# A change to a kernel

A Trainium2 kernel in Tile for eight cores. Each change is traced through the code before it is run; then its result is given, and at the end why.

## The inputs

From the reference program:

~~~python
kernel_name = 'mk_adaln_d1_jaxref_r8_69dcf3'
~~~

The reference program's inputs, by name, type and shape, before any split over the cores:

~~~text
L0_attn_x: bfloat16 [8, 512, 128]
L0_attn_Wq: bfloat16 [128, 128]
L0_attn_Wk: bfloat16 [128, 128]
L0_attn_Wv: bfloat16 [128, 128]
L0_attn_Wo: bfloat16 [128, 128]
L0_attn_Wg1: bfloat16 [128, 8]
L0_attn_Wg2: bfloat16 [8, 128]
L0_attn_ln_w: bfloat16 [128]
L0_attn_ln_b: bfloat16 [128]
L0_ffn_ln1_w: bfloat16 [128]
L0_ffn_ln1_b: bfloat16 [128]
L0_ffn_w_qkv: bfloat16 [128, 384]
L0_ffn_w_proj: bfloat16 [128, 128]
L0_ffn_ln2_w: bfloat16 [128]
L0_ffn_ln2_b: bfloat16 [128]
L0_ffn_gate_w: bfloat16 [128, 8]
L0_ffn_gate_b: bfloat16 [8]
L0_ffn_w1: bfloat16 [8, 128, 512]
L0_ffn_w2: bfloat16 [8, 512, 128]
L0_c: bfloat16 [8, 128]
L0_wmod: bfloat16 [128, 768]
~~~

## The kernel

This version passes the check below.

~~~python
import numpy as np
import concourse.bass as bass
import concourse.tile as tile
from concourse import mybir
F32 = mybir.dt.float32
F16 = mybir.dt.float16
BF16 = mybir.dt.bfloat16
U32 = mybir.dt.uint32
A = mybir.AluOpType
AF = mybir.ActivationFunctionType
PSUM = bass.MemoryType.PSUM
SHIFT = 36.0
def input_shard_spec():
    m = ("core_a", "core_b", "hbm")
    return {"L0_attn_x": (m, None, None), "L0_c": (m, None)}
def _consts():
    d = np.arange(128) % 8
    inv = 1.0 / 10000.0 ** (np.arange(0, 8, 2) / 8.0)
    ang = np.arange(512)[None, :] * inv[d % 4][:, None]
    cos, sin = np.cos(ang), np.sin(ang)
    ident = np.eye(128)
    rot = np.zeros((128, 128))
    for m in range(128):
        if m % 8 < 4:
            rot[m + 4, m] = -1.0
        else:
            rot[m - 4, m] = 1.0
    dmask = 0.125 * ((np.arange(128) % 64)[:, None] <= np.arange(64)[None, :])
    h = np.arange(128) // 8
    bd = 0.125 * (h[:, None] == h[None, :])
    cen = ident - 1.0 / 128.0
    parts = [("ident", ident), ("rot", rot), ("dmask", dmask), ("bd", bd), ("cen", cen),
             ("mask4", (h[:, None] % 4) == np.arange(4)[None, :])]
    for b in range(4):
        parts += [(f"cos{b}", cos[:, 128 * b:128 * b + 128]), (f"sin{b}", sin[:, 128 * b:128 * b + 128])]
    off, cols, arr = {}, 0, []
    for n, p in parts:
        off[n] = (cols, cols + p.shape[1])
        cols += p.shape[1]
        arr.append(np.asarray(p, np.float64))
    c16 = np.concatenate(arr, 1).astype(np.float16)
    klo = -((np.arange(128) % 16) >= 8).astype(np.float32)[:, None]
    iota = np.broadcast_to(np.arange(8, dtype=np.float32), (128, 8))
    c32 = np.ascontiguousarray(np.concatenate([ident.astype(np.float32), klo, iota], 1))
    sel = np.zeros((8, 8, 128), np.float16)
    for e in range(8):
        sel[e, e, :] = 1.0
    return c16, off, c32, sel.reshape(8, 1024)
class _Op:
    def __init__(self, eng, fn, name, args, kw):
        self.eng, self.fn, self.name, self.args, self.kw = eng, fn, name, args, kw
        self._aps = self._keys = None
    def aps(self):
        if self._aps is None:
            self._aps = self._find()
        return self._aps
    def _find(self):
        kw = dict(self.kw)
        a = list(self.args)
        if self.name == "send":
            return a[0], [a[1]]
        out = kw.pop("out") if "out" in kw else a.pop(0)
        return out, [x for x in a + list(kw.values()) if isinstance(x, bass.AP)]
    def mode(self):
        return (self.kw["lhsT"].shape[0], self.kw["lhsT"].shape[1] <= 64) if self.name == "matmul" and self.kw["lhsT"].shape[0] in (32, 64) else None
    def cost(self):
        o, ins = self.aps()
        size = lambda x: int(np.prod(x.shape[1:]))
        n = size(o)
        ps = any(x.space == PSUM for x in [o] + ins)
        scal = sum(1 for x in ins[1:] if size(x) == 1)
        if self.eng == "T":
            if self.name == "transpose":
                return 0.22 if ins[0].dtype == F32 else 0.108
            r = self.kw["rhs"]
            c = max(0.028, size(r) / 1200.0)
            if self.kw["lhsT"].shape[0] <= 32 and size(r) >= 256:
                c *= 0.65
            return c * 2 if r.dtype == F32 else c
        if self.eng == "A":
            return ((61 if ps else 112) + n) / 1200.0 + 0.093 * scal
        if self.name == "send":
            return 0.15
        if self.eng == "P":
            if self.name == "tensor_tensor":
                return (0.505 if A.pow in self.args else 0.13) if n == 1 else (100 + 2.4 * n) / 1000.0
            return (90 + 1.1 * n) / 1000.0
        if self.name == "reciprocal":
            return 0.07 + 0.0061 * n
        if self.name in ("bn_stats", "max", "max_index", "tensor_reduce"):
            n = size(ins[0])
        half = all(x.dtype in (F16, BF16) for x in [o] + ins if size(x) > 1)
        if not ps and half and self.name == "tensor_tensor":
            n = n / 2
        elif not ps and self.name in ("tensor_copy", "tensor_scalar") and not scal:
            n = n / (4 if half else 2)
        return (65 + n) / 960.0 + (0.03 * scal if not ps else 0.05 * scal)
class _Rec:
    def __init__(self, eng, obj):
        self._e, self._o = eng, obj
    def __getattr__(self, name):
        fn = getattr(self._o, name)
        return lambda *a, **k: _Op(self._e, fn, name, a, k)
class _Alloc:
    def __init__(self, specs, pair=False):
        self.specs, self.pair = specs, pair
class _Sched:
    def __init__(self, tc, step, ps, allowed):
        self.tc, self.step, self.ps, self.allowed = tc, step, ps, allowed
        self.psname = ps[:].tensor.name
        self.ready, self.free = {}, {"T": 0.0, "A": 0.0, "P": 0.0, "V": 0.0}
        self.left, self.rel = [0] * 8, [0.0] * 8
        self.prev, self.mode = {}, None
        self.nosync = mybir.DependencyInfo(mybir.DependencyClass.NoSync, mybir.DependencyReason.DATA)
    def keys(self, ap):
        n = ap.tensor.name
        if n != self.psname:
            return [n]
        row = ap.ap[0][0]
        b = (ap.offset % row) // (row // 8)
        return [b, b + 1] if len(ap.ap) == 3 and ap.ap[1][0] == row // 8 and ap.ap[1][1] == 2 else [b]
    def banks(self, it, t):
        ok = [b for b in self.allowed(it.pair) if self.left[b] <= 0]
        if it.pair:
            c = [b for b in (0, 2, 4) if b in ok and b + 1 in ok]
            if not c:
                return None
            b = min(c, key=lambda b: (max(t, self.rel[b], self.rel[b + 1]), b))
            return max(self.rel[b], self.rel[b + 1]), [b, b + 1]
        if len(ok) < len(it.specs):
            return None
        pick = sorted(ok, key=lambda b: (max(t, self.rel[b]), -b))[:len(it.specs)]
        return max(self.rel[b] for b in pick), pick
    def start(self, ln):
        it = ln["it"]
        if callable(it):
            return ln["t"] if it() else None
        if isinstance(it, _Alloc):
            t = 0.0 if it.pair else ln["t"]
            r = self.banks(it, t)
            if r is None:
                return None
            ln["pick"] = r[1]
            return max(t, r[0])
        t = self.free[it.eng]
        if it._keys is None:
            o, ins = it.aps()
            it._keys = self.keys(o), [k for x in ins for k in self.keys(x)]
        okeys, ikeys = it._keys
        if True:
            for k in ikeys:
                r = self.ready.get(k)
                if r:
                    t = max(t, r[0] + (0.0 if r[1] == it.eng == "T" else 0.2 if r[1] == "T" else 0.11))
        if it.eng == "T" and it.mode() != self.mode:
            t += 0.1
        for k in okeys:
            if type(k) is int:
                t = max(t, self.ready[k][0] + 0.1 if self.ready[k][1] == "alloc" else 0.0)
        return t
    def view(self, bank, spec):
        shape, dt = spec[0], spec[1]
        n = int(np.prod(shape[1:]))
        v = self.ps[0:shape[0], bank, :]
        v = (v if dt == F32 else v.bitcast(dt))[:, 0:n]
        return v.rearrange("p (a b) -> p a b", b=shape[2]) if len(shape) == 3 else v
    def emit(self, ln, s):
        it = ln["it"]
        if callable(it):
            return None
        if isinstance(it, _Alloc):
            for b in ln["pick"]:
                self.left[b], self.rel[b], self.ready[b] = 0, s, (s, "alloc")
            if it.pair:
                b = ln["pick"][0]
                self.left[b] = self.left[b + 1] = it.specs[0][2]
                return self.ps[:, b:b + 2, :]
            val = []
            for b, spec in zip(ln["pick"], it.specs):
                self.left[b] = spec[2]
                val.append(self.view(b, spec))
            return val[0] if len(val) == 1 else val
        o, ins = it.aps()
        f = s + it.cost()
        if it.eng == "T":
            self.mode = it.mode()
        self.log.append((s, f, it.eng, o.tensor.name, ln["p"], s - self.free[it.eng]))
        self.free[it.eng] = f
        val = it.fn(*it.args, **it.kw)
        self.pin(it.eng, val.ins)
        for k in self.keys(o):
            self.ready[k] = (f, it.eng)
        for x in ins:
            for k in self.keys(x):
                if type(k) is int:
                    self.left[k] -= 1
                    self.rel[k] = max(self.rel[k], f)
        ln["t"] = f + (0.2 if it.eng == "T" else 0.11)
        return val
    def pin(self, eng, i):
        if eng in self.prev:
            self.tc.add_manual_dep(i, self.prev[eng], self.nosync, reason="engine order")
        self.prev[eng] = i.name
    def run(self, lanes):
        L = []
        for prio, t, g in lanes:
            L.append({"p": prio, "t": t, "g": g, "it": next(g)})
        while L:
            best = None
            for ln in L:
                s = self.start(ln)
                if s is not None:
                    k = (s + self.step * ln["p"], ln["p"])
                    if best is None or k < best[0]:
                        best = (k, s, ln)
            if best is None:
                raise RuntimeError("lanes stuck: " + str([(x["p"], getattr(x["it"], "specs", x["it"])) for x in L]))
            _, s, ln = best
            try:
                ln["it"] = ln["g"].send(self.emit(ln, s))
            except StopIteration:
                L.remove(ln)
    log = []
def kernel(tc, ins, outs):
    nc = tc.nc
    SINGLES = (1, 2, 3, 4, 5, 6)
    STEP = 0.02
    PRIO = [0, 0.1, 4.3, 4, 0, 0, 4.4, 1.5, 0, 5.1, 9.8, 7.7, 6.3, 2.5, 20]
    out = outs[0]
    c16_np, off, c32_np, sel_np = _consts()
    c16_d = nc.inline_tensor(c16_np, name="c16tab")
    c32_d = nc.inline_tensor(c32_np, name="c32tab")
    sel_d = nc.inline_tensor(sel_np, name="seltab")
    G = lambda k: ins["L0_" + k]
    T, C, V, P = _Rec("T", nc.tensor), _Rec("A", nc.scalar), _Rec("V", nc.vector), _Rec("P", nc.gpsimd)
    from contextlib import ExitStack
    with ExitStack() as es:
        pool = lambda n, b, **kw: es.enter_context(tc.tile_pool(name=n, bufs=b, **kw))
        cp = pool("const", 1)
        sb = pool("work", 4)
        ap_ = pool("pexp", 8)
        keep = pool("keep", 1)
        psum = pool("psum", 1, space=PSUM)
        flag = set()
        def allowed(pair):
            if pair:
                return range(7)
            return range(7) if "q3" not in flag or "exps" in flag else SINGLES
        ps = psum.tile([128, 8, 512], F32, name="ps")
        sch = _Sched(tc, STEP, ps, allowed)
        M = lambda shape, dt, name, n=1: _Alloc([(shape, dt, n)])
        M2 = lambda *sp: _Alloc([(s, d, n) for s, d, _, n in sp])
        B = lambda name: _Alloc([([128, 2, 512], F32, 1)], True)
        S = lambda shape, dt, name: sb.tile(shape, dt, tag=name, name=name)
        def const(shape, dt, name, t=None):
            tl = cp.tile(shape, dt, name=name)
            if t is not None:
                sch.ready[tl[:].tensor.name] = (t, "D")
            return tl
        na, nb = off["cos0"][0], off["cos1"][0]
        X0 = const([128, 128], BF16, "X0", 2.1)
        XR = const([128, 3, 128], BF16, "XR", 5.0)
        XS = [X0[:]] + [XR[:, b, :] for b in range(3)]
        c16 = const([128, nb], F16, "c16", 3.7)
        c16r = const([128, c16_np.shape[1] - nb], F16, "c16r", 9.0)
        c32 = const([128, c32_np.shape[1]], F32, "c32", 6.0)
        wma = const([128, 256], BF16, "wma", 2.9)
        wmb = const([128, 512], BF16, "wmb", 6.4)
        crow = const([1, 128], BF16, "crow", 2.6)
        rows = const([8, 128], BF16, "rows", 9.0)
        wqk = const([128, 256], BF16, "wqk", 4.1)
        wv = const([128, 128], BF16, "wv", 4.6)
        wg1 = const([128, 8], BF16, "wg1", 5.2)
        wg = const([128, 128], F16, "wg")
        wg2 = const([8, 128], BF16, "wg2", 5.4)
        wo = const([128, 128], BF16, "wo", 6.8)
        wqkv2 = const([128, 384], BF16, "wqkv2", 9.5)
        wproj = const([128, 128], BF16, "wproj", 10.5)
        gw = const([128, 8], BF16, "gw", 10.7)
        gbias = const([1, 8], BF16, "gbias", 10.9)
        sel = const([8, 8, 128], F16, "sel", 11.0)
        W1 = const([128, 8, 512], BF16, "W1", 15.0)
        W2 = const([128, 8, 4, 128], BF16, "W2", 18.0)
        warm = cp.tile([128, 1], F32, name="warm")
        nc.vector.memset(warm[:], 0.0)
        nc.scalar.activation(warm[:], warm[:], AF.Tanh)
        q = nc.sync.dma_start
        q(out=X0[:], in_=G("attn_x")[0, 0:128, :])
        nc.scalar.dma_start(out=crow[:], in_=G("c")[0:1, :])
        q(out=wma[:], in_=G("wmod")[:, 0:256])
        q(out=c16[:], in_=c16_d[:, 0:nb])
        q(out=wqk[:, 0:128], in_=G("attn_Wq")[:, :])
        q(out=wqk[:, 128:256], in_=G("attn_Wk")[:, :])
        q(out=wv[:], in_=G("attn_Wv")[:, :])
        q(out=XR[:], in_=G("attn_x")[0, 128:512, :].rearrange("(b p) d -> p b d", p=128))
        q(out=wg1[:], in_=G("attn_Wg1")[:, :])
        q(out=wg2[:], in_=G("attn_Wg2")[:, :])
        q(out=wmb[:], in_=G("wmod")[:, 256:768])
        q(out=c32[:], in_=c32_d[:, :])
        q(out=wo[:], in_=G("attn_Wo")[:, :])
        nc.vector.memset(rows[:], 0.0)
        for i, n in enumerate(["attn_ln_w", "attn_ln_b", "ffn_ln1_w", "ffn_ln1_b", "ffn_ln2_w", "ffn_ln2_b"]):
            q(out=rows[i:i + 1, :], in_=G(n)[:].unsqueeze(0))
        q(out=wqkv2[:], in_=G("ffn_w_qkv")[:, :])
        q(out=c16r[:], in_=c16_d[:, nb:])
        q(out=wproj[:], in_=G("ffn_w_proj")[:, :])
        q(out=gw[:], in_=G("ffn_gate_w")[:, :])
        q(out=gbias[:], in_=G("ffn_gate_b")[:].unsqueeze(0))
        q(out=sel[:].rearrange("k e p -> k (e p)"), in_=sel_d[:, :])
        q(out=W1[:], in_=G("ffn_w1")[:, :, :].rearrange("e d h -> d e h"))
        q(out=W2[:], in_=G("ffn_w2")[:, :, :].rearrange("e (c p) d -> p e c d", c=4))
        K = lambda n: c16[:, off[n][0]:off[n][1]]
        def rope(b):
            if b == 0:
                return c16[:, na:na + 256]
            return c16r[:, 256 * (b - 1):256 * b]
        ident32 = c32[:, 0:128]
        klo = c32[:, 128:129]
        iota8 = c32[:, 129:137]
        ident16 = K("ident")
        mhalf = cp.tile([128, 1], F32, name="mhalf")
        nc.vector.memset(mhalf[:], -0.5)
        shiftc = cp.tile([128, 1], F32, name="shiftc")
        nc.vector.memset(shiftc[:], -SHIFT)
        ones1 = cp.tile([1, 128], BF16, name="ones1")
        nc.vector.memset(ones1[:], 1.0)
        per = lambda shape, dt, n: [keep.tile(shape, dt, name=f"{n}_{b}") for b in range(4)]
        X1, H2, XP = per([128, 128], F32, "X1"), per([128, 128], F32, "H2"), per([128, 128], F32, "XP")
        mask4 = cp.tile([128, 4, 128], F16, name="mask4")
        modc = cp.tile([128, 2], F32, name="modc")
        sbb = cp.tile([128, 128], F32, name="sbb")
        cbb = cp.tile([128, 128], F32, name="cbb")
        gab = cp.tile([128, 2, 128], F32, name="gab")
        gbb = gab[:, 1, :]
        cols = cp.tile([128, 8], F32, name="cols")
        wc = cp.tile([128, 128], F16, name="wc")
        wp = cp.tile([128, 6, 128], BF16, name="wp")
        gw32 = cp.tile([128, 8], F32, name="gw32")
        sc = cp.tile([128, 128], F16, name="sc")
        has = lambda *k: (lambda: all(x in flag for x in k))
        def setup_mod():
            tcr = cp.tile([1, 128], F32, name="tcr")
            yield C.activation(tcr[:], crow[:], AF.Tanh, scale=0.5)
            srow = cp.tile([1, 128], F16, name="srow")
            yield V.scalar_tensor_tensor(srow[:], tcr[:], 1.0, crow[:], A.add, A.mult)
            scp = yield M([128, 128], F32, "scp")
            yield T.matmul(scp[:], lhsT=srow[:], rhs=ones1[:], start=True, stop=True)
            yield V.tensor_scalar(sc[:], scp[:], 0.5, None, A.mult)
            modc_p = yield M([128, 2], F32, "modc_p", 2)
            for j in range(2):
                yield T.matmul(modc_p[:, j:j + 1], lhsT=wma[:, 128 * j:128 * (j + 1)], rhs=sc[:, 0:1], start=True, stop=True)
            yield V.tensor_copy(modc[:, 0:1], modc_p[:, 0:1])
            yield V.tensor_scalar(modc[:, 1:2], modc_p[:, 1:2], 1.0, None, A.add)
            flag.add("modc")
        def setup_gate():
            yield has("p1_0")
            idb = cp.tile([128, 128], BF16, name="idb")
            yield V.tensor_copy(idb[:], ident16)
            wg1p = yield M([8, 128], BF16, "wg1p")
            yield T.transpose(wg1p[:], wg1[:], idb[:])
            wg1T = cp.tile([8, 128], BF16, name="wg1T")
            yield C.copy(wg1T[:], wg1p[:])
            wgp = yield M([128, 128], F32, "wgp")
            yield T.matmul(wgp[:], lhsT=wg1T[:], rhs=wg2[:], start=True, stop=True)
            yield C.copy(wg[:], wgp[:])
            flag.add("wg")
            colp = yield M([128, 8], BF16, "colp")
            yield T.transpose(colp[:], rows[:], idb[0:8, 0:8])
            yield C.copy(cols[:], colp[:])
            flag.add("cols")
        def setup_rest():
            yield has("p1_0")
            modb_p = yield M([128, 4, 128], F32, "modb_p")
            yield T.matmul(modb_p[:], lhsT=sc[:], rhs=wmb[:], start=True, stop=True)
            modb = cp.tile([128, 4, 128], F32, name="modb")
            yield C.copy(modb[:], modb_p[:])
            gv = modb[:].rearrange("p (u v) d -> p u v d", u=4, v=1)[:, ::3, 0, :]
            mag = cp.tile([128, 2, 128], F32, name="mag")
            yield C.activation(mag[:], gv, AF.Abs)
            sgn = cp.tile([128, 2, 128], F32, name="sgn")
            yield P.tensor_scalar(sgn[:], gv, 0.0, 2.0, A.is_ge, A.mult)
            yield P.tensor_scalar(mag[:], mag[:], 0.25, 0.0, A.max, A.add)
            yield V.scalar_tensor_tensor(gab[:], sgn[:], -1.0, mag[:], A.add, A.mult)
            yield P.tensor_copy(sbb[:], modb[:, 1, :])
            yield P.tensor_scalar(cbb[:], modb[:, 2, :], 1.0, 1.0, A.mult, A.add)
            flag.add("mods")
            wog = cp.tile([128, 128], F32, name="wog")
            yield P.tensor_tensor(wog[:], wo[:], gab[:, 0, :], A.mult)
            wog16 = cp.tile([128, 128], F16, name="wog16")
            yield P.tensor_copy(wog16[:], wog[:])
            yield has("cols")
            lbb = cp.tile([128, 128], F16, name="lbb")
            yield P.tensor_copy(lbb[:], cols[:, 1:2].to_broadcast([128, 128]))
            wa = cp.tile([128, 128], F16, name="wa")
            yield V.tensor_scalar(wa[:], wog[:], cols[:, 0:1], None, A.mult)
            wcp = yield M([128, 2, 128], F32, "wcp", 2)
            yield T.matmul(wcp[:, 0, :], lhsT=K("cen"), rhs=wa[:], start=True, stop=True)
            yield T.matmul(wcp[:, 1, :], lhsT=lbb[:], rhs=wog16[:], start=True, stop=True)
            yield C.copy(wc[:], wcp[:, 0, :])
            lbw = cp.tile([128, 128], F32, name="lbw")
            yield C.copy(lbw[:], wcp[:, 1, :])
            flag.add("wc")
            for b in range(4):
                yield P.tensor_tensor(XP[b][:], XS[b], lbw[:], A.add)
                flag.add(f"XP{b}")
        def setup_wp():
            yield P.tensor_copy(mask4[:], K("mask4").unsqueeze(2).to_broadcast([128, 4, 128]))
            yield P.memset(wp[:, 0:4, :], 0.0)
            for part in range(2):
                dst = wp[:, 4:6, :].rearrange("p t (h a d) -> p (t h) a d", a=2, d=8)[:, :, part, :]
                src = wqkv2[:, 128:256].rearrange("p (h d) -> p h d", d=8)
                yield P.tensor_copy(dst, src)
            for r in range(2):
                for part in range(2):
                    dst = wp[:, 2 * r:2 * r + 2, :].rearrange("p t (g s a d) -> p (t g) s a d", g=4, s=2, a=2)[:, :, r, part, :]
                    src = wqkv2[:, 0:128].rearrange("p (u s d) -> p u s d", s=2, d=8)[:, :, r, :]
                    yield P.tensor_copy(dst, src)
            flag.add("wp")
            yield P.tensor_copy(gw32[:], gw[:])
            flag.add("gw32")
        def stats(src, tag):
            st = S([128, 6], F32, tag + "st")
            yield V.bn_stats(st[:], src)
            mv = S([128, 2], F32, tag + "mv")
            yield V.bn_aggr(mv[:], st[:])
            return mv
        def rstd(mv, tag):
            ve = S([128, 1], F32, tag + "ve")
            yield P.tensor_scalar(ve[:], mv[:, 1:2], 1.0, 1e-5, A.mult, A.add)
            rs = S([128, 1], F32, tag + "rs")
            yield P.tensor_tensor(rs[:], ve[:], mhalf[:], A.pow)
            return rs
        kks, vts, q2s, k2s, v2s = {}, {}, {}, {}, {}
        def stage1(b):
            mv = yield from stats(XS[b], "a")
            rs = yield from rstd(mv, "a")
            z = S([128, 128], F16, "z")
            if b == 0:
                yield V.tensor_scalar(z[:], XS[b], mv[:, 0:1], rs[:], A.subtract, A.mult)
            else:
                nm = S([128, 1], F32, "nm")
                yield P.tensor_tensor(nm[:], mv[:, 0:1], rs[:], A.mult)
                yield P.tensor_scalar(nm[:], nm[:], -1.0, 0.0, A.mult, A.add)
                yield C.activation(z[:], XS[b], AF.Identity, bias=nm[:], scale=rs[:])
            zp = yield M([128, 128], F16, "zp")
            yield T.transpose(zp[:], z[:], ident16)
            hT = S([128, 128], F16, "hT")
            yield has("modc")
            if b == 0:
                yield V.tensor_scalar(hT[:], zp[:], modc[:, 1:2], modc[:, 0:1], A.mult, A.add)
            else:
                yield C.activation(hT[:], zp[:], AF.Identity, bias=modc[:, 0:1], scale=modc[:, 1:2])
            pp = yield M([128, 4, 128], F32, "p1", 4)
            p1, pv = pp[:, 0:2, :], pp[:, 2:4, :]
            yield T.matmul(p1[:, 0, :], lhsT=wqk[:, 0:128], rhs=hT[:], start=True, stop=True)
            yield T.matmul(p1[:, 1, :], lhsT=wqk[:, 128:256], rhs=hT[:], start=True, stop=True)
            yield T.matmul(pv[:, 0, :], lhsT=hT[:], rhs=wv[:], start=True, stop=True)
            flag.add(f"p1_{b}")
            th = S([128, 2, 128], F32, "th")
            yield C.activation(th[:], p1[:], AF.Tanh, scale=0.5)
            qk = S([128, 2, 128], F16, "qk")
            yield V.scalar_tensor_tensor(qk[:], th[:], 1.0, p1[:], A.add, A.mult)
            yield has("wg")
            yield T.matmul(pv[:, 1, :], lhsT=hT[:], rhs=wg[:], start=True, stop=True)
            vt = keep.tile([128, 128], F16, name=f"vt{b}")
            yield C.copy(vt[:], pv[:, 0, :])
            tt = S([128, 2, 2, 128], F16, "tt")
            yield V.tensor_tensor(tt[:], qk[:].unsqueeze(1).to_broadcast([128, 2, 2, 128]),
                                  rope(b).rearrange("p (s i) -> p s i", s=2).unsqueeze(2).to_broadcast([128, 2, 2, 128]), A.mult)
            tg = S([128, 128], F32, "tg")
            yield C.activation(tg[:], pv[:, 1, :], AF.Tanh, scale=0.5)
            p3 = yield M([128, 3, 128], F32, "p3")
            yield T.matmul(p3[:, 0:2, :], lhsT=K("ident"), rhs=tt[:, 0], start=True, stop=False)
            yield T.matmul(p3[:, 0:2, :], lhsT=K("rot"), rhs=tt[:, 1], start=False, stop=True)
            yield T.matmul(p3[:, 2, :], lhsT=tt[:, 0, 1, :], rhs=K("ident"), start=True, stop=False)
            yield T.matmul(p3[:, 2, :], lhsT=tt[:, 1, 1, :], rhs=K("rot"), start=False, stop=True)
            kk = keep.tile([128, 3, 128], F16, name=f"kk{b}")
            yield C.copy(kk[:], p3[:])
            kks[b], vts[b] = kk, vt
            flag.add(f"kk{b}")
            qm = S([128, 4, 128], F16, "qm")
            yield (P if b > 1 else V).tensor_tensor(qm[:], kk[:, 0, :].unsqueeze(1).to_broadcast([128, 4, 128]),
                                  mask4[:], A.mult)
            em = [S([128, 2, 4, 64], F16, f"em{gp}") for gp in range(2)]
            sm = S([128, 2, 128], F16, "sm")
            a0 = 1 if b == 0 else 0
            for gp in range(2):
                ep = yield M2(([128, 256], F32, "ep0", 1), ([128, 256], F32, "ep1", 1))
                for a in range(2):
                    for gi in range(2):
                        g = 2 * gp + gi
                        yield T.matmul(ep[gi][64 * a:64 * a + 64, :],
                                       lhsT=kk[32 * g:32 * g + 32, 1, 64 * a:64 * a + 64],
                                       rhs=qm[32 * g:32 * g + 32, :, 64 * a:64 * a + 64], start=True, stop=True)
                for gi in range(2):
                    yield V.tensor_tensor(em[gp][:, gi], ep[gi][:].rearrange("p (r i) -> p r i", r=4),
                                          K("dmask").unsqueeze(1).to_broadcast([128, 4, 64]), A.mult)
            yield has(*[f"kk{x}" for x in range(b)])
            stp = yield M([128, 2, 128], F32, "stp")
            for a in range(a0, 2):
                mm = [(kks[bb][:, 2, :], vts[bb][:]) for bb in range(b)]
                if a:
                    mm.append((kk[0:64, 2, :], vt[0:64, :]))
                for i, (l, rh) in enumerate(mm):
                    yield T.matmul(stp[:, a, :], lhsT=l, rhs=rh, start=(i == 0), stop=(i == len(mm) - 1))
            yield V.tensor_tensor(sm[:, a0:2, :], stp[:, a0:2, :],
                                  K("bd").unsqueeze(1).to_broadcast([128, 2 - a0, 128]), A.mult)
            op = yield M2(([128, 128], F32, "op0", 1), ([128, 128], F32, "op1", 1))
            og = S([128, 128], F16, "og")
            first = [True, True]
            for a in range(a0, 2):
                hs = slice(64 * a, 64 * a + 64)
                yield T.matmul(op[a][hs, :], lhsT=kk[:, 0, hs], rhs=sm[:, a, :], start=True, stop=False, skip_group_check=True)
                first[a] = False
            for h in range(16):
                for a in range(2):
                    hs = slice(64 * a, 64 * a + 64)
                    yield T.matmul(op[a][hs, 8 * h:8 * h + 8], lhsT=em[h // 8][hs, (h // 4) % 2, h % 4, :],
                                   rhs=vt[hs, 8 * h:8 * h + 8], start=first[a], stop=(h == 15), skip_group_check=True)
                    first[a] = False
            for a in range(2):
                hs = slice(64 * a, 64 * a + 64)
                yield V.scalar_tensor_tensor(og[hs, :], tg[hs, :], 1.0, op[a][hs, :], A.add, A.mult)
            zop = yield M([128, 128], F16, "zop")
            yield T.transpose(zop[:], og[:], ident16)
            mv = yield from stats(og[:], "b")
            oT = S([128, 128], F16, "oT")
            yield C.copy(oT[:], zop[:])
            rs = yield from rstd(mv, "b")
            yield has("wc", f"XP{b}")
            xp = yield M([128, 128], F32, "xp")
            yield T.matmul(xp[:], lhsT=oT[:], rhs=wc[:], start=True, stop=True)
            yield V.scalar_tensor_tensor(X1[b][:], xp[:], rs[:], XP[b][:], A.mult, A.add)
            mv = yield from stats(X1[b][:], "c")
            rs = yield from rstd(mv, "c")
            w = S([128, 128], F32, "w")
            yield V.scalar_tensor_tensor(w[:], X1[b][:], mv[:, 0:1], cbb[:], A.subtract, A.mult)
            yield V.scalar_tensor_tensor(H2[b][:], w[:], rs[:], sbb[:], A.mult, A.add)
            mv = yield from stats(H2[b][:], "d")
            rs = yield from rstd(mv, "d")
            z3 = S([128, 128], F32, "z3")
            yield V.tensor_scalar(z3[:], H2[b][:], mv[:, 0:1], rs[:], A.subtract, A.mult)
            z3p = yield M([128, 128], F32, "z3p")
            yield T.transpose(z3p[:], z3[:], ident32)
            l1 = S([128, 128], F32, "l1")
            yield C.activation(l1[:], z3p[:], AF.Identity, bias=cols[:, 3:4], scale=cols[:, 2:3])
            lh = S([128, 128], F16, "lh")
            yield V.tensor_copy(lh[:], l1[:])
            ll = S([128, 128], F16, "ll")
            yield V.tensor_tensor(ll[:], l1[:], lh[:], A.subtract)
            yield has("wp")
            p5, p4 = yield M2(([128, 3, 128], F32, "p5", 3), ([128, 4, 128], F32, "p4", 1))
            for i in range(2):
                yield T.matmul(p5[:, i, :], lhsT=wp[:, 4 + i, :], rhs=lh[:], start=True, stop=False)
                yield T.matmul(p5[:, i, :], lhsT=wp[:, 4 + i, :], rhs=ll[:], start=False, stop=True)
            yield T.matmul(p5[:, 2, :], lhsT=lh[:], rhs=wqkv2[:, 256:384], start=True, stop=True)
            khi = S([128, 2, 128], F16, "khi")
            yield C.copy(khi[:], p5[:, 0:2, :])
            for i in range(4):
                yield T.matmul(p4[:, i, :], lhsT=wp[:, i, :], rhs=lh[:], start=True, stop=False)
                yield T.matmul(p4[:, i, :], lhsT=wp[:, i, :], rhs=ll[:], start=False, stop=True)
            k2 = keep.tile([128, 2, 128], F16, name=f"k2_{b}")
            yield V.scalar_tensor_tensor(k2[:], khi[:], klo, p5[:, 0:2, :], A.mult, A.add)
            q2 = keep.tile([128, 2, 2, 128], F16, name=f"q2_{b}")
            yield C.copy(q2[:].rearrange("p r t i -> p (r t) i"), p4[:])
            v2 = keep.tile([128, 16, 9], F16, name=f"v2_{b}")
            yield P.memset(v2[:, :, 8:9], 1.0)
            yield C.copy(v2[:, :, 0:8], p5[:, 2, :].rearrange("p (h d) -> p h d", d=8))
            q2s[b], k2s[b], v2s[b] = q2, k2, v2
            flag.add(f"q{b}")
        av = {}
        queue = []
        todo = [(i, j) for i in range(4) for j in range(4)]
        def nextpair():
            for i, j in todo:
                if f"q{i}" in flag and f"q{j}" in flag:
                    return (i, j)
        left = {i: 8 for i in range(4)}
        def scores():
            while todo:
                yield nextpair
                i, j = nextpair()
                todo.remove((i, j))
                for gp in range(2):
                    sp = yield B("sp")
                    for t in range(2):
                        for gi in range(2):
                            g = 2 * gp + gi
                            yield T.matmul(sp[:, gi, 256 * t:256 * t + 256], lhsT=k2s[j][32 * g:32 * g + 32, t, :],
                                           rhs=q2s[i][32 * g:32 * g + 32, :, t, :], start=True, stop=True)
                    pe = ap_.tile([128, 2, 2, 2, 128], BF16, tag="pe", name="pe")
                    yield C.activation(pe[:].rearrange("p g t r i -> p g (t r i)"), sp[:], AF.Exp,
                                                     bias=shiftc[:], scale=float(8 ** -0.5))
                    queue.append((j, i, gp, pe))
            flag.add("exps")
        def values():
            first = None
            avA = ps[:, 7, 0:432].rearrange("p (i c) -> p i c", c=144)
            sch.left[7], sch.ready[7] = 6, (0.0, "alloc")
            for i in range(3):
                av[i] = avA[:, i, :]
            for n in range(32):
                yield lambda: len(queue) > n
                j, i, gp, pe = queue[n]
                if i == 3 and 3 not in av:
                    yield lambda: sch.left[7] <= 0
                    sch.left[7] = 2
                    av[3] = ps[:, 7, 0:144]
                if first != (i == 3):
                    first, st = (i == 3), True
                for gi in range(2):
                    for t in range(2):
                        for r in range(2):
                            h = t * 8 + (2 * gp + gi) * 2 + r
                            yield T.matmul(av[i][:, 9 * h:9 * h + 9], lhsT=pe[:, gi, t, r, :], rhs=v2s[j][:, h, :],
                                           start=st, stop=False, skip_group_check=True)
                            st = False
                            flag.add("av")
                left[i] -= 1
        OUT = per([128, 128], BF16, "OUT")
        every = keep.tile([128, 8, 4, 128], BF16, name="every")
        every2 = keep.tile([128, 8, 4, 128], BF16, name="every2")
        RCMIN, RCMAX = 1e-30, 1e26
        okt = cp.tile([128, 4, 16], F16, name="okt")
        ones16 = cp.tile([128, 8], F16, name="ones16")
        nc.vector.memset(ones16[:], 1.0)
        bad = cp.tile([1, 8], F32, name="bad")
        bads = cp.tile([1, 8, 8], F32, name="bads")
        badi = cp.tile([1, 1], mybir.dt.int32, name="badi")
        GC = 0.7978845608028654
        HG = per([128, 4, 128], F16, "HG")
        ohs, r2s = {}, {}
        def post(i, retry=False):
            yield lambda: left[i] == 0
            a3 = av[i].rearrange("p (h e) -> p h e", e=9)
            rc = S([128, 16], F32, "rc")
            yield V.reciprocal(rc[:], a3[:, :, 8])
            if not retry:
                cl = S([128, 16], F32, "cl")
                yield P.tensor_scalar(cl[:], rc[:], RCMAX, RCMIN, A.min, A.max)
                yield V.tensor_tensor(okt[:, i, :], cl[:], rc[:], A.is_equal)
                flag.add(f"ok{i}")
            y = S([128, 16, 8], F16, "y")
            yield V.tensor_tensor(y[:], a3[:, :, 0:8], rc[:].unsqueeze(2).to_broadcast([128, 16, 8]), A.mult)
            yp = yield M([128, 128], F16, "yp")
            yield T.transpose(yp[:], y[:].rearrange("p h d -> p (h d)"), ident16)
            yT = S([128, 128], F16, "yT")
            yield V.tensor_copy(yT[:], yp[:])
            xp = yield M([128, 128], F32, "xp2")
            yield T.matmul(xp[:], lhsT=yT[:], rhs=wproj[:], start=True, stop=True)
            x2 = S([128, 128], F32, "x2")
            yield V.tensor_tensor(x2[:], H2[i][:], xp[:], A.add)
            mv = yield from stats(x2[:], "e")
            rs = yield from rstd(mv, "e")
            z4 = S([128, 128], F32, "z4")
            yield V.tensor_scalar(z4[:], x2[:], mv[:, 0:1], rs[:], A.subtract, A.mult)
            z4p = yield M([128, 128], F32, "z4p")
            yield T.transpose(z4p[:], z4[:], ident32)
            l2 = S([128, 128], F32, "l2")
            yield V.tensor_scalar(l2[:], z4p[:], cols[:, 4:5], cols[:, 5:6], A.mult, A.add)
            gx = S([128, 128], F32, "gx")
            yield P.tensor_tensor(gx[:], x2[:], gbb, A.mult)
            r2 = keep.tile([128, 128], F32, name=f"r2_{i}")
            yield P.tensor_tensor(r2[:], gx[:], X1[i][:], A.add)
            r2s[i] = r2
            yield has("gw32")
            lgp = yield M([128, 8], F32, "lgp", 2)
            yield T.matmul(lgp[:], lhsT=l2[:], rhs=gw32[:], start=True, stop=False)
            yield T.matmul(lgp[:], lhsT=ones1[:], rhs=gbias[:], start=False, stop=True)
            m8 = S([128, 8], F32, "m8")
            yield V.max(out=m8[:], in_=lgp[:])
            ix = S([128, 8], U32, "ix")
            yield V.max_index(out=ix[:], in_max=m8[:], in_values=lgp[:])
            oh = keep.tile([128, 8], F16, name=f"oh{i}")
            yield V.tensor_tensor(oh[:], iota8, ix[:, 0:1].to_broadcast([128, 8]), A.is_equal)
            ohs[i] = oh
            ohp = yield M([8, 128], F16, "ohp")
            yield T.transpose(ohp[:], oh[:], ident16)
            ohT = S([8, 128], F16, "ohT")
            yield V.tensor_copy(ohT[:], ohp[:])
            xm = S([128, 8, 128], F16, "xm")
            mk = yield M2(([128, 4, 128], F32, "mk0", 1), ([128, 4, 128], F32, "mk1", 1))
            for hf in range(2):
                for e in range(4):
                    yield T.matmul(mk[hf][:, e, :], lhsT=sel[:, 4 * hf + e, :], rhs=ohT[:], start=True, stop=True)
            for hf in range(2):
                yield V.tensor_tensor(xm[:, 4 * hf:4 * hf + 4, :], l2[:].unsqueeze(1).to_broadcast([128, 4, 128]), mk[hf][:], A.mult)
            hp = yield M([128, 4, 128], F32, "hp", 3 if i < 3 else 1)
            for e in range(8):
                for c in range(4):
                    yield T.matmul(hp[:, c, :], lhsT=W1[:, e, 128 * c:128 * c + 128], rhs=xm[:, e, :],
                                   start=(e == 0 and c == 0), stop=(e == 7), skip_group_check=True)
            if i < 3:
                u = S([128, 4, 128], F32, "u")
                yield C.activation(u[:], hp[:], AF.Square)
                yield P.tensor_scalar(u[:], u[:], 0.044715 * GC, GC, A.mult, A.add)
                yield V.tensor_tensor(u[:], u[:], hp[:], A.mult)
                t = S([128, 4, 128], F16, "t")
                yield C.activation(t[:], u[:], AF.Tanh)
                yield V.scalar_tensor_tensor(HG[i][:], t[:], 1.0, hp[:], A.add, A.mult)
            else:
                yield has("exps")
                yield C.activation(HG[i][:], hp[:], AF.Gelu_apprx_tanh)
        def moe2(i):
            ym = S([128, 8, 128], F16, "ym")
            yps = yield M2(([128, 4, 128], F32, "yp20", 1), ([128, 4, 128], F32, "yp21", 1))
            for hf in range(2):
                yp2 = yps[hf]
                for c in range(4):
                    yield T.matmul(yp2[:], lhsT=HG[i][:, c, :], rhs=W2[:, 4 * hf:4 * hf + 4, c, :], start=(c == 0), stop=(c == 3))
                yield V.tensor_tensor(ym[:, 4 * hf:4 * hf + 4, :], yp2[:],
                                      ohs[i][:, 4 * hf:4 * hf + 4].unsqueeze(2).to_broadcast([128, 4, 128]), A.mult)
            ysp = yield M([128, 128], F32, "ysp")
            for e in range(8):
                yield T.matmul(ysp[:], lhsT=ident16, rhs=ym[:, e, :], start=(e == 0), stop=(e == 7))
            fo = S([128, 128], F32, "fo")
            if i < 3:
                yield V.scalar_tensor_tensor(fo[:], ysp[:], 0.5, gbb, A.mult, A.mult)
            else:
                yield V.tensor_tensor(fo[:], ysp[:], gbb, A.mult)
            yield V.tensor_tensor(OUT[i][:], fo[:], r2s[i][:], A.add)
        def both(i):
            yield from post(i)
            yield from moe2(i)
            yield _Op("P", send, "send", (every[:, :, i, :], OUT[i][:], cc, i), {})
        def send(dst, src, c, k):
            inc = c.remote_dma_broadcast_einops(dst, src, remote_sem=c.sems[k], repeat="R p f -> S p R f")
            trig = c.last_trigger
            c.wait_inc(c.sems[k], inc, acquire=[dst])
            if k < 4:
                nc.sync.dma_start(out=out[:, 128 * k:128 * k + 128, :].rearrange("r p d -> p r d"), in_=dst)
            return trig
        def guard():
            yield has("ok0", "ok1", "ok2", "ok3")
            okp = yield M([1, 64], F32, "okp")
            yield T.matmul(okp[:], lhsT=ones16[:, 0:1], rhs=okt[:].rearrange("p i h -> p (i h)"), start=True, stop=True)
            tot = cp.tile([1, 1], F32, name="tot")
            yield V.tensor_reduce(tot[:], okp[:], mybir.AxisListType.X, A.add)
            yield V.tensor_scalar(bad[:], tot[:].to_broadcast([1, 8]), 8191.5, None, A.is_lt)
            yield _Op("P", send, "send", (bads[:], bad[:], cc, 4), {})
        def retry(i):
            acc = yield M([128, 144], F32, "acc", 2)
            st = True
            for h in range(16):
                t, g, r = h // 8, (h // 2) % 4, h % 2
                sp = yield M([128, 512], F32, "sr", 2)
                for j in range(4):
                    yield T.matmul(sp[:, 128 * j:128 * j + 128], lhsT=q2s[i][32 * g:32 * g + 32, r, t, :],
                                   rhs=k2s[j][32 * g:32 * g + 32, t, :], start=True, stop=True)
                nm = S([128, 1], F32, "rm")
                yield V.tensor_reduce(nm[:], sp[:], mybir.AxisListType.X, A.max)
                yield V.tensor_scalar(nm[:], nm[:], -float(8 ** -0.5), None, A.mult)
                pr = S([128, 512], F16, "pr")
                yield C.activation(pr[:], sp[:], AF.Exp, bias=nm[:], scale=float(8 ** -0.5))
                for j in range(4):
                    prp = yield M([128, 128], F16, "prp")
                    yield T.transpose(prp[:], pr[:, 128 * j:128 * j + 128], ident16)
                    prT = S([128, 128], F16, "prT")
                    yield V.tensor_copy(prT[:], prp[:])
                    yield T.matmul(acc[:, 9 * h:9 * h + 9], lhsT=prT[:], rhs=v2s[j][:, h, :], start=st,
                                   stop=(h == 15 and j == 3), skip_group_check=True)
                    st = False
            av[i] = acc[:]
        def retries():
            for i in range(4):
                yield from retry(i)
                yield from post(i, True)
                yield from moe2(i)
        lanes = [(PRIO[0], 0.0, setup_mod()), (PRIO[1], 0.0, setup_gate()), (PRIO[2], 0.0, setup_rest()), (PRIO[3], 0.0, setup_wp())]
        for b in range(4):
            lanes.append((PRIO[4 + b], 0.0, stage1(b)))
        lanes += [(PRIO[8], 0.0, scores()), (PRIO[9], 0.0, values())]
        for i in range(4):
            lanes.append((PRIO[10 + i], 0.0, both(i)))
        lanes.append((PRIO[14], 0.0, guard()))
        with tc.collective(replica_groups=[list(range(8))], shared_outs=[every[:], bads[:]], sems=5) as cc:
            sch.run(lanes)
        nc.vector.tensor_reduce(badi[:], bads[:, :, 0], mybir.AxisListType.X, A.max)
        again = nc.values_load(badi[0:1, 0:1], min_val=0, max_val=1)
        with tc.If(again != 0):
            _Sched(tc, STEP, ps, lambda pair: range(8)).run([(0, 0.0, retries())])
            with tc.collective(replica_groups=[list(range(8))], shared_outs=[every2[:]], sems=4) as c2:
                for i in range(4):
                    send(every2[:, :, i, :], OUT[i][:], c2, i)
~~~

## The check

Each version is built for the chip and then run in the instruction-level simulator with its race detector on. The run must end, and the outputs must be finite and agree with the reference within bounds. A version can fail by a data race, a semaphore race, a deadlock, NaN or inf, wrong values, a read of memory that it has not written, or a refusal by the build. The simulator fills memory that was never written with NaN and refuses most reads of bytes that still belong to an earlier tile. Tile gives a tile its slot at its first write; tiles of one tag take their slots in the order in which the code first writes them, while other ready work may be reordered; a deadlock over slots is found when the kernel is built.

## Change 1, to the kernel above

~~~diff
--- before.py
+++ after.py
@@ -9,7 +9,7 @@
 A = mybir.AluOpType
 AF = mybir.ActivationFunctionType
 PSUM = bass.MemoryType.PSUM
-SHIFT = 36.0
+SHIFT = 82.0
 def input_shard_spec():
     m = ("core_a", "core_b", "hbm")
     return {"L0_attn_x": (m, None, None), "L0_c": (m, None)}
@@ -620,7 +620,7 @@
         OUT = per([128, 128], BF16, "OUT")
         every = keep.tile([128, 8, 4, 128], BF16, name="every")
         every2 = keep.tile([128, 8, 4, 128], BF16, name="every2")
-        RCMIN, RCMAX = 1e-30, 1e26
+        RCMIN, RCMAX = 1e-30, 1e30
         okt = cp.tile([128, 4, 16], F16, name="okt")
         ones16 = cp.tile([128, 8], F16, name="ones16")
         nc.vector.memset(ones16[:], 1.0)
~~~

### Trace

1. Hunk 1: `SHIFT = 82.0` replaces 36.0. It is read only by `nc.vector.memset(shiftc[:], -SHIFT)`, whose [128,1] fp32 tile is the bias of the Exp in `scores()`. Hunk 2: `RCMIN, RCMAX = 1e-30, 1e30` replaces the 1e26 upper bound, read only by the clamp in `post`. No shape, tag, bank, semaphore or loop count changes.

2. Exp arithmetic. `pe` is BF16, with fp32's exponent range. A score of 0 gives exp(-82) ≈ 2.4e-36, above the smallest normal of about 1.2e-38. Terms leave the normal range below a score of about -5.3. Overflow moves from about 124 up to about 170.

3. Guard range. `cl` equals `rc` only when 1e-30 ≤ rc ≤ 1e30, so the denominator must lie in [1e-30, 1e30]. With D the denominator without shift, ln D must lie in about [12.9, 151]; before, in about [-23.9, 105]. With 512 keys of score near 0, ln D = 6.2, the denominator is 1.2e-33 and rc about 8e32: finite, yet clamped to 1e30, so `is_equal` gives 0.

4. Is precision lost silently in an accepted row? Acceptance needs a denominator of at least 1e-30. A term lost below 1.2e-38 is about 1e-8 of it, and 512 of them about 6e-6. The bounds tolerate that, so accepted rows stay right.

5. Rejected rows: `okt` holds 4·16·128 = 8192 flags. `tot` below 8191.5 sets `bad`; a single 0 gives 8191. Core results go into `bads`, and `badi` is the maximum over eight cores, so every core takes the same side of `tc.If(again != 0)`. No core enters the second collective alone. The branch is likely newly executed and must be traced.

6. Retry scheduler: a fresh `_Sched`, empty `ready`, `left` all 0, banks 0 to 7. `acc` takes one bank with 2 reads (the reciprocal and the `y` multiply in `post`), `sr` one with 2 (max and Exp), `prp` one with 1. Three banks at most are live, so allocation cannot stick. `has("gw32")` and `has("exps")` are already true, and `left[i] == 0` holds after `values()`.

7. Retry indices: h=0 gives t,g,r = 0,0,0; h=7 gives 0,3,1; h=15 gives 1,3,1. The main path has `h = t * 8 + (2 * gp + gi) * 2 + r`, the same mapping. `q2s[i][32g.., r, t, :]` as lhsT and `k2s[j][.., t, :]` as rhs give [query, key], so the free-axis max is the row max. Exp has bias minus scaled max, so every value is at most 1 and F16 suffices. Four transposes turn the keys onto partitions for `v2s[j]`.

8. Does the accumulation in `acc` survive 64 matmuls? Only h=0, j=0 has `start=st` True. The Trainium skill's PSUM page states that it clears bits over the bank and later matmuls overwrite where clear, add where set. Columns 9h to 9h+8 are thus overwritten at j=0 and added for j=1..3. The `sr` starts fall in another bank.

9. Reuse: `post(i, True)` skips the `okt` write, rewrites HG, `r2_i` and OUT after the first collective ended, and sends from OUT into `every2` with four semaphores. The final DMA rewrites `out` on the same sync queue as the first. The Trainium skill's DMA page says a queue does not order two DMAs; here Tile's tracked dependencies order the two writes. All these instructions were already built in the passing version, so space and legality are unchanged.

10. Could NaN arise before the retry? rc becomes inf only for a denominator below about 3e-39, meaning ln D below about -6. With 512 keys that needs every score of a row below about -6, such as a strongly negative common offset in a head. The input distribution is not printed. Moderate scores give finite rc of 1e30 to 1e36 and finite `y`; even an inf would fail `is_equal` and be overwritten in the retry, though it would have appeared on the way.

11. Weighing: accepted rows are accurate, rejected rows go through a retry whose indices and counts check out. The riskiest access is the rarely run retry, closed by `nm` holding its own row max and by the common `badi`. Residual risk is inf on the way, then the second write of `out`. A pass is the forecast.

Verdict before the run: it passes the check (chance of passing: 68 in 100).

### Result

The version passed the check.

## Why change 1 passed

A near version produced NaN or inf:

~~~text
concourse.bass_interp.WorkerFailure: Worker process crashed during simulation: 1 (exit code 1), 2 (exit code 1), 3 (exit code 1), 4 (exit code 1), 5 (exit code 1), 6 (exit code 1), 7 (exit code 1), 8 (exit code 1)
Worker 1 raised bass_rust.NonfiniteError: dt.float32@ps_109_set:[[4096, 128], [1, 1024]]_acted has 131072 nonfinite elements, 100%
(The other workers' errors are in this exception's `raised`, and on stderr.)
~~~

From that version to this one:

~~~diff
--- before.py
+++ after.py
@@ -10,5 +10,5 @@
 AF = mybir.ActivationFunctionType
 PSUM = bass.MemoryType.PSUM
-SHIFT = -200.0
+SHIFT = 82.0
 def input_shard_spec():
     m = ("core_a", "core_b", "hbm")
@@ -621,5 +621,5 @@
         every = keep.tile([128, 8, 4, 128], BF16, name="every")
         every2 = keep.tile([128, 8, 4, 128], BF16, name="every2")
-        RCMIN, RCMAX = 1e-30, 1e26
+        RCMIN, RCMAX = 1e-30, 1e30
         okt = cp.tile([128, 4, 16], F16, name="okt")
         ones16 = cp.tile([128, 8], F16, name="ones16")
~~~

The likeliest break is `C.activation(pe[:]..., sp[:], AF.Exp, bias=shiftc[:], ...)`. With fp32 range, Exp overflows when the scaled score plus the bias exceeds about 88.7. The near version's `SHIFT = -200.0` made the bias +200, so any scaled score above about -111 gives inf. Its message, 100% of 131072 elements (128 × 1024, the size of the two-bank `sp` pair), fits that instruction, though it names only `ps`. The retry could not help, since the inf arises before the guard. Here the bias is -82, and overflow needs a scaled score above about 170.7.

The other end is underflow. Rows near score 0 have a denominator near 1.2e-33, whose reciprocal of about 8e32 is finite but above `RCMAX = 1e30`. The line `V.tensor_tensor(okt[:, i, :], cl[:], rc[:], A.is_equal)` then marks the row, and `with tc.If(again != 0):` recomputes with `bias=nm[:]`, minus the row's own scaled maximum. A row that stays inside the range has a denominator of at least 1e-30, against which terms below 1.2e-38 are negligible. Either arm therefore gives right values. These rules come from the code and the float formats. No printed run shows which arm was taken.

On a chip. No chip run of this version is shown, and a pass in the simulator leaves that open.

The trace in hindsight. Steps 2 to 5 decided it: finite exponentials, a guard that rejects weak denominators, and one common branch decision. Steps 7 and 8 showed the recomputation sound: the head mapping agrees and the 64 matmuls share a single start. Two details are off, and the forecast turns on neither. Step 9 credits `post(i, True)` with rewriting and sending `OUT`, but `moe2(i)` writes `OUT` and the closing loop over `c2` sends it. Step 10's bound on ln D is about -6.7 (ln 3e-39 plus 82), not -6.

Step 5's "likely newly executed" is a guess, since the input values are not printed, and the pass does not settle it. Step 10's doubt, an infinite reciprocal below a denominator of about 3e-39, is answered only as far as the run goes: on these inputs no inf stopped it. Step 9's ordering of the two output writes rests on Tile's dependency tracking. The run reported no race, but does not show that the second write ran.

To carry over. When a softmax's fixed shift and its acceptance bounds change together, check the exponential's overflow at one end and the finite reciprocal at the other. Then check that every row outside the bounds reaches a recomputation with its own maximum.
